# A change to a kernel

A Trainium2 kernel in Tile. Each change is traced through the code before it is run; then its result is given, and at the end why.

## The inputs

The reference program's inputs, by name, type and shape:

~~~text
x: float32 [16, 128, 256]
ctx_1024: float32 [16, 128, 256]
g_xattn: float32 [1]
g_ffn: float32 [1]
L0_xattn_wq: float32 [256, 256]
L0_xattn_bq: float32 [256]
L0_xattn_wk: float32 [256, 256]
L0_xattn_bk: float32 [256]
L0_xattn_wv: float32 [256, 256]
L0_xattn_bv: float32 [256]
L0_xattn_wo: float32 [256, 256]
L0_xattn_bo: float32 [256]
L0_ffn_ln_gamma: float32 [256]
L0_ffn_ln_beta: float32 [256]
L0_ffn_Wr: float32 [8, 256]
L0_ffn_W12: float32 [8, 2048, 256]
L0_ffn_W3: float32 [8, 256, 1024]
~~~

## The kernel

This version passes the check below.

~~~python
from contextlib import ExitStack
import concourse.bass as bass
import concourse.tile as tile
from concourse import mybir
from concourse.masks import make_identity
from concourse._compat import with_exitstack
F32 = mybir.dt.float32
BF16 = mybir.dt.bfloat16
I32 = mybir.dt.int32
AF = mybir.ActivationFunctionType
ALU = mybir.AluOpType
AX = mybir.AxisListType
PSUM = bass.MemoryType.PSUM
PE = mybir.EngineType.PE
ACT = mybir.EngineType.Activation
DVE = mybir.EngineType.DVE
DRAM = bass.MemoryType.DRAM
P = 128
D = 256
DC = D // P
NB = 16
NT = NB * P
GB = 4
NG = NB // GB
GT = GB * P
H = 16
HD = D // H
NS = 4
E = 8
K = 2
FF = 1024
FC = FF // P
CAP = 640
CT = CAP // P
NA = E * CT
NW = CT - 1
BANK = 512
ROW = D + E + 1
LN_EPS = 1e-5
CLAMP = 10000.0
MASKED = -1e30
@with_exitstack
def flamingo_block(
    ctx: ExitStack,
    tc: tile.TileContext,
    x: bass.AP,
    ctxT: bass.AP,
    g_xattn: bass.AP,
    g_ffn: bass.AP,
    wqT: bass.AP,
    bq: bass.AP,
    wkT: bass.AP,
    bk: bass.AP,
    wvT: bass.AP,
    bv: bass.AP,
    woT: bass.AP,
    bo: bass.AP,
    gamma: bass.AP,
    beta: bass.AP,
    wrT: bass.AP,
    w12T: bass.AP,
    w3T: bass.AP,
    out: bass.AP,
):
    nc = tc.nc
    const = ctx.enter_context(tc.tile_pool(name="const", bufs=1))
    dram = ctx.enter_context(tc.tile_pool(name="dram", bufs=1, space=DRAM))
    wpool = ctx.enter_context(tc.tile_pool(name="wpool", bufs=2))
    slot_d = dram.tile([E * CAP + K * NT, ROW], F32, name="slot_d")
    acc_d = dram.tile([NT + P, D], F32, name="acc_d")
    xs = []
    ctxs = []
    def load_group(g):
        xg = const.tile([P, GB, D], F32, name=f"x_{g}")
        nc.sync.dma_start(xg, x[g * GB : (g + 1) * GB].rearrange("b t d -> t b d"))
        xs.append(xg)
        cg = const.tile([P, DC, GT], F32, name=f"ctx_{g}")
        nc.sync.dma_start(
            cg, ctxT[:, g * GT : (g + 1) * GT].rearrange("(c p) t -> p c t", p=P)
        )
        ctxs.append(cg)
    def load_square(src, name):
        t = const.tile([P, DC, D], F32, name=name)
        nc.sync.dma_start(t, src.rearrange("(c p) o -> p c o", p=P))
        return t
    def load_col(src, name):
        t = const.tile([P, DC], F32, name=name)
        with nc.allow_non_contiguous_dma(reason="one bias per partition"):
            nc.scalar.dma_start(t, src.rearrange("(c p) -> p c", p=P))
        return t
    def load_row(src, name, n=D):
        t = const.tile([P, n], F32, name=name)
        nc.scalar.dma_start(t, src.partition_broadcast(P))
        return t
    load_group(0)
    wk_sb = load_square(wkT, "wk_sb")
    wq_sb = load_square(wqT, "wq_sb")
    wv_sb = load_square(wvT, "wv_sb")
    wo_sb = load_square(woT, "wo_sb")
    wr_sb = const.tile([P, DC, E], F32, name="wr_sb")
    nc.sync.dma_start(wr_sb, wrT.rearrange("(c p) e -> p c e", p=P))
    bk_sb = load_col(bk, "bk_sb")
    bq_sb = load_col(bq, "bq_sb")
    bv_sb = load_col(bv, "bv_sb")
    bo_sb = load_row(bo, "bo_sb")
    ga_sb = load_row(gamma, "ga_sb")
    be_sb = load_row(beta, "be_sb")
    gx_sb = load_row(g_xattn, "gx_sb", 1)
    gf_sb = load_row(g_ffn, "gf_sb", 1)
    for g in range(1, NG):
        load_group(g)
    ident = const.tile([P, P], F32, name="ident")
    make_identity(nc, ident)
    ident_b = const.tile([P, P], BF16, name="ident_b")
    nc.vector.tensor_copy(ident_b, ident)
    causal = const.tile([P, 4, P], BF16, name="causal")
    nc.gpsimd.memset(causal, 0.0)
    nc.gpsimd.affine_select(
        out=causal,
        in_=causal,
        compare_op=ALU.is_ge,
        fill=MASKED,
        base=0,
        pattern=[[0, 4], [-1, P]],
        channel_multiplier=1,
    )
    lower = const.tile([P, P], F32, name="lower")
    nc.gpsimd.memset(lower, 1.0)
    nc.gpsimd.affine_select(
        out=lower,
        in_=lower,
        compare_op=ALU.is_gt,
        fill=0.0,
        base=0,
        pattern=[[1, P]],
        channel_multiplier=-1,
    )
    ones = const.tile([P, P], F32, name="ones")
    nc.gpsimd.memset(ones, 1.0)
    iota_i = const.tile([P, E], I32, name="iota_i")
    nc.gpsimd.iota(iota_i, pattern=[[1, E]], base=0, channel_multiplier=0)
    iota_f = const.tile([P, E], F32, name="iota_f")
    nc.vector.tensor_copy(iota_f, iota_i)
    tok_i = const.tile([P, NB], I32, name="tok_i")
    nc.gpsimd.iota(tok_i, pattern=[[P, NB]], base=0, channel_multiplier=1)
    tok_f = const.tile([P, NB], F32, name="tok_f")
    nc.vector.tensor_copy(tok_f, tok_i)
    zrow = const.tile([P, ROW], F32, name="zrow")
    nc.gpsimd.memset(zrow, 0.0)
    nc.vector.tensor_scalar(
        zrow[:, ROW - 1 : ROW], tok_f[:, 0:1], float(NT), None, ALU.add
    )
    nc.sync.dma_start(
        slot_d[0 : E * CAP, :].rearrange("(a p) r -> p a r", p=P),
        zrow.unsqueeze(1).to_broadcast([P, NA, ROW]),
    )
    nc.sync.dma_start(acc_d[NT : NT + P, :], zrow[:, 0:D])
    def load_expert(e):
        w12 = wpool.tile([P, DC, 2 * FF], F32, tag="w12", name=f"w12_{e}")
        for c in range(DC):
            nc.sync.dma_start(w12[:, c, :], w12T[e, c * P : (c + 1) * P, :])
        w3 = wpool.tile([P, FC, D], F32, tag="w3", name=f"w3_{e}")
        nc.sync.dma_start(w3, w3T[e].rearrange("(c p) d -> p c d", p=P))
        return w12, w3
    weights = {0: load_expert(0), 1: load_expert(1)}
    past_i = const.tile([P, K, NB], I32, name="past_i")
    nc.gpsimd.iota(
        past_i, pattern=[[P, K], [K * P, NB]], base=E * CAP + 1, channel_multiplier=1
    )
    past = const.tile([P, K, NB], F32, name="past")
    nc.vector.tensor_copy(past, past_i)
    first = const.tile([P, E], F32, name="first")
    nc.vector.tensor_scalar(first, iota_f, float(CAP), 1.0, ALU.mult, ALU.add)
    rev = const.tile([P, E], F32, name="rev")
    nc.vector.tensor_scalar(rev, iota_f, -1.0, float(E), ALU.mult, ALU.add)
    sofar = const.tile([P, E], F32, name="sofar")
    nc.vector.memset(sofar, 0.0)
    par = const.tile([P, 2], F32, name="par")
    idv = ident.rearrange("p (s a j) -> p s a j", s=NS, a=2)
    for a in range(2):
        nc.vector.tensor_reduce(par[:, a : a + 1], idv[:, :, a, :], AX.XY, ALU.add)
    minus_half = const.tile([P, GB], F32, name="minus_half")
    nc.gpsimd.memset(minus_half, -0.5)
    tgx = const.tile([P, 1], F32, name="tgx")
    nc.scalar.activation(tgx, gx_sb, AF.Tanh)
    tgf = const.tile([P, 1], F32, name="tgf")
    nc.scalar.activation(tgf, gf_sb, AF.Tanh)
    bkp = const.tile([P, DC, 2], F32, name="bkp")
    for a in range(2):
        nc.vector.tensor_scalar(bkp[:, :, a], bk_sb, par[:, a : a + 1], None, ALU.mult)
    bqs = const.tile([P, DC], F32, name="bqs")
    nc.vector.tensor_scalar(bqs, bq_sb, HD**-0.5, None, ALU.mult)
    bvb = const.tile([P, DC, P], F32, name="bvb")
    nc.vector.tensor_copy(bvb, bv_sb.unsqueeze(2).to_broadcast([P, DC, P]))
    bog = const.tile([P, D], F32, name="bog")
    vps = []
    for i in range(2):
        vp = const.tile([P, GB, H, 2 * HD], F32, name=f"vp_{i}")
        nc.gpsimd.memset(vp, 0.0)
        vps.append(vp)
    sel = const.tile([H, DC, NS, 2, HD], F32, name="sel")
    nc.gpsimd.memset(sel, 0.0)
    for oc in range(DC):
        nc.gpsimd.affine_select(
            out=sel[:, oc, :, :, :],
            in_=sel[:, oc, :, :, :],
            compare_op=ALU.not_equal,
            fill=1.0,
            base=-2 * oc,
            pattern=[[-2 * DC, NS], [-1, 2], [0, HD]],
            channel_multiplier=1,
        )
    logits = const.tile([P, NB, E], F32, name="logits")
    ysbs = []
    for i in range(2):
        ysb = const.tile([P, CT, D], F32, name=f"ysb_{i}")
        nc.gpsimd.memset(ysb, 0.0)
        ysbs.append(ysb)
    slot = const.tile([P, K, NB], I32, name="slot")
    width = const.tile([1, E], I32, name="width")
    with tc.tile_pool(name="grp", bufs=2) as grp, tc.tile_pool(
        name="wk", bufs=2
    ) as wk, tc.tile_pool(name="small", bufs=4) as small, tc.tile_pool(
        name="ps_s", bufs=3, space=PSUM
    ) as ps_s, tc.tile_pool(name="ps_m", bufs=2, space=PSUM) as ps_m:
        xns, keos, xnTs, qTs, xn2s = {}, {}, {}, {}, {}
        def unit_k(g, oc):
            xg, cg = xs[g], ctxs[g]
            if oc == 0:
                st = small.tile([P, GB, 6], F32, tag="st", name=f"st_{g}")
                mv = small.tile([P, GB, 2], F32, tag="mv", name=f"mv_{g}")
                for i in range(GB):
                    nc.vector.bn_stats(st[:, i, :], xg[:, i, :])
                    nc.vector.bn_aggr(mv[:, i, :], st[:, i, :])
                ve = small.tile([P, GB], F32, tag="ve", name=f"ve_{g}")
                nc.vector.tensor_scalar(ve, mv[:, :, 1], LN_EPS, None, ALU.add)
                rs = small.tile([P, GB], F32, tag="rs", name=f"rs_{g}")
                nc.gpsimd.tensor_tensor(rs, ve, minus_half, ALU.pow)
                xn = grp.tile([P, GB, D], F32, tag="xn", name=f"xn_{g}", bufs=1)
                for b in range(GB):
                    nc.vector.tensor_scalar(
                        xn[:, b, :],
                        xg[:, b, :],
                        mv[:, b, 0:1],
                        rs[:, b : b + 1],
                        ALU.subtract,
                        ALU.mult,
                    )
                    nc.gpsimd.tensor_tensor(xg[:, b, :], xg[:, b, :], bog, ALU.add)
                xns[g] = xn
                keos[g] = grp.tile([P, DC, GB, 2, P], F32, tag="keo", name=f"keo_{g}")
            pk = ps_m.tile([P, GT], F32, tag="m", name=f"pk_{g}_{oc}")
            for c in range(DC):
                nc.tensor.matmul(
                    pk,
                    lhsT=wk_sb[:, c, oc * P : (oc + 1) * P],
                    rhs=cg[:, c, :],
                    start=(c == 0),
                    stop=(c == DC - 1),
                )
            for a in range(2):
                nc.scalar.activation(
                    keos[g][:, oc, :, a, :],
                    pk.rearrange("p (b t) -> p b t", b=GB),
                    AF.Identity,
                    bias=bkp[:, oc, a : a + 1],
                    scale=par[:, a : a + 1],
                )
        def unit_t(g):
            xnTs[g] = grp.tile([P, DC, GT], F32, tag="xnT", name=f"xnT_{g}", bufs=1)
            for c in range(DC):
                pt = ps_m.tile([P, GT], F32, tag="m", name=f"pt_{g}_{c}")
                for b in range(GB):
                    nc.tensor.transpose(
                        pt[:, b * P : (b + 1) * P],
                        xns[g][:, b, c * P : (c + 1) * P],
                        ident,
                    )
                nc.scalar.copy(xnTs[g][:, c, :], pt)
            qTs[g] = grp.tile([P, DC, GT], F32, tag="qT", name=f"qT_{g}")
        def unit_q(g, oc):
            pq = ps_m.tile([P, GT], F32, tag="m", name=f"pq_{g}_{oc}")
            for c in range(DC):
                nc.tensor.matmul(
                    pq,
                    lhsT=wq_sb[:, c, oc * P : (oc + 1) * P],
                    rhs=xnTs[g][:, c, :],
                    start=(c == 0),
                    stop=(c == DC - 1),
                )
            nc.scalar.activation(
                qTs[g][:, oc, :],
                pq,
                AF.Identity,
                bias=bqs[:, oc : oc + 1],
                scale=HD**-0.5,
            )
        def unit_v(g, bs):
            cg, vp = ctxs[g], vps[g % 2]
            vpv = vp.rearrange("p b (k a) (h d) -> p b k a h d", a=2, h=2)
            for b in bs:
                pv = ps_m.tile([P, D], F32, tag="m", name=f"pv_{g}_{b}")
                for c in range(DC):
                    nc.tensor.matmul(
                        pv,
                        lhsT=cg[:, c, b * P : (b + 1) * P],
                        rhs=wv_sb[:, c, :],
                        start=(c == 0),
                        stop=(c == DC - 1),
                    )
                pvv = pv.rearrange("p (k a d) -> p k a d", a=2, d=HD)
                for a in range(2):
                    nc.scalar.copy(vpv[:, b, :, a, a, :], pvv[:, :, a, :])
        def unit_bias():
            pbv = ps_m.tile([P, D], F32, tag="m", name="pbv")
            for c in range(DC):
                nc.tensor.matmul(
                    pbv,
                    lhsT=bvb[:, c, :],
                    rhs=wo_sb[:, c, :],
                    start=(c == 0),
                    stop=(c == DC - 1),
                )
            nc.vector.tensor_tensor(bog, pbv, bo_sb, ALU.add)
            nc.vector.tensor_scalar(bog, bog, tgx[:, 0:1], None, ALU.mult)
        def scores(t):
            g, b = divmod(t, GB)
            qT, keo = qTs[g], keos[g]
            pss = []
            for q in range(2):
                psc = ps_s.tile([P, 2, 2 * DC, P], F32, tag="s", name=f"ps_{t}_{q}")
                for i in range(2):
                    nc.tensor.matmul(
                        psc[:, i, :, :], lhsT=ident_b, rhs=causal, start=True, stop=False
                    )
                pss.append(psc)
            for oc in range(DC):
                for s in range(NS):
                    rows = slice(32 * s, 32 * s + 32)
                    nc.tensor.matmul(
                        pss[s // 2][:, s % 2, 2 * oc : 2 * oc + 2, :],
                        lhsT=qT[rows, oc, b * P : (b + 1) * P],
                        rhs=keo[rows, oc, b, :, :],
                        start=False,
                        stop=(oc == DC - 1),
                    )
            prs = []
            sm = small.tile([P, 2, 2, 2 * DC], F32, tag="sm", name=f"sm_{t}")
            for q in range(2):
                mx = small.tile([P, 2, 2 * DC], F32, tag="mx", name=f"mx_{t}_{q}")
                nc.vector.tensor_reduce(mx, pss[q], AX.X, ALU.max, negate=True)
                pr = wk.tile([P, 2, 2 * DC, P], F32, tag="pr", name=f"pr_{t}_{q}", bufs=4)
                for i in range(2):
                    for j in range(2 * DC):
                        nc.scalar.activation(
                            pr[:, i, j, :],
                            pss[q][:, i, j, :],
                            AF.Exp,
                            bias=mx[:, i, j : j + 1],
                        )
                nc.vector.tensor_reduce(sm[:, q, :, :], pr, AX.X, ALU.add)
                prs.append(pr)
            rd = small.tile([P, H], F32, tag="rd", name=f"rd_{t}")
            nc.vector.reciprocal(rd, sm.rearrange("p q i j -> p (q i j)"))
            return prs, rd
        def turned(t, q, prs):
            ppt = ps_s.tile([P, 2, 2 * DC, P], F32, tag="s", name=f"pp_{t}_{q}")
            for i in range(2):
                for j in range(2 * DC):
                    nc.tensor.transpose(ppt[:, i, j, :], prs[0][q][:, i, j, :], ident)
            prT = wk.tile([P, 2, 2 * DC, P], F32, tag="prT", name=f"prT_{t}_{q}", bufs=3)
            nc.scalar.copy(prT, ppt)
            return prT
        def weighted(t, prTs, rd):
            g, b = divmod(t, GB)
            vp = vps[g % 2]
            prd = ps_m.tile([H, P], F32, tag="m", name=f"prd_{t}")
            nc.tensor.transpose(prd, rd, ident)
            rdT = wk.tile([H, P], F32, tag="rdT", name=f"rdT_{t}")
            nc.vector.tensor_copy(rdT, prd)
            po = ps_m.tile([P, 2, DC, P], F32, tag="m", name=f"po_{t}")
            for oc in range(DC):
                for a in range(2):
                    for s in range(NS):
                        h = oc * (H // DC) + 2 * s + a
                        nc.tensor.matmul(
                            po[32 * s : 32 * s + 32, 0, oc, :],
                            lhsT=vp[:, b, h, :],
                            rhs=prTs[s // 2][:, s % 2, 2 * oc + a, :],
                            start=(a == 0),
                            stop=(a == 1),
                        )
            return po, rdT
        def divided(t, po, rd):
            for oc in range(DC):
                nc.tensor.matmul(
                    po[:, 1, oc, :],
                    lhsT=sel[:, oc, :, :, :].rearrange("k s a d -> k (s a d)"),
                    rhs=rd,
                    start=True,
                    stop=True,
                )
            rb = wk.tile([P, DC, P], F32, tag="rb", name=f"rb_{t}")
            nc.scalar.copy(rb, po[:, 1, :, :])
            oT = wk.tile([P, DC, P], F32, tag="oT", name=f"oT_{t}")
            nc.vector.tensor_tensor(oT, po[:, 0, :, :], rb, ALU.mult)
            return oT
        def attended(t, oT):
            g, b = divmod(t, GB)
            x1 = xs[g][:, b, :]
            pp = ps_m.tile([P, D], F32, tag="m", name=f"pp_{t}")
            for c in range(DC):
                nc.tensor.matmul(
                    pp,
                    lhsT=oT[:, c, :],
                    rhs=wo_sb[:, c, :],
                    start=(c == 0),
                    stop=(c == DC - 1),
                )
            nc.vector.scalar_tensor_tensor(x1, pp, tgx[:, 0:1], x1, ALU.mult, ALU.add)
            st = small.tile([P, 6], F32, tag="st1", name=f"st1_{t}")
            nc.vector.bn_stats(st, x1)
            mv = small.tile([P, 2], F32, tag="mv1", name=f"mv1_{t}")
            nc.vector.bn_aggr(mv, st)
            ve = small.tile([P, 1], F32, tag="ve1", name=f"ve1_{t}")
            nc.vector.tensor_scalar(
                ve, mv[:, 1:2], 1.0 + LN_EPS, LN_EPS * LN_EPS, ALU.mult, ALU.add
            )
            rs = small.tile([P, 1], F32, tag="rs1", name=f"rs1_{t}")
            nc.gpsimd.tensor_tensor(rs, ve, minus_half[:, 0:1], ALU.pow)
            h2 = wk.tile([P, D], F32, tag="h2", name=f"h2_{t}")
            nc.vector.tensor_scalar(
                h2, x1, mv[:, 0:1], rs[:, 0:1], ALU.subtract, ALU.mult
            )
            if b == 0:
                xn2s[g] = grp.tile([P, GB, ROW], F32, tag="xn2", name=f"xn2_{g}")
                nc.gpsimd.tensor_copy(
                    xn2s[g][:, :, ROW - 1], tok_f[:, g * GB : (g + 1) * GB]
                )
            xn2 = xn2s[g]
            nc.gpsimd.tensor_tensor(h2, h2, ga_sb, ALU.mult)
            normed = nc.gpsimd.tensor_tensor(xn2[:, b, 0:D], h2, be_sb, ALU.add).ins
            if b == GB - 1:
                rows = slice(g * GT, (g + 1) * GT)
                nc.sync.dma_start(
                    acc_d[rows, :].rearrange("(b t) d -> t b d", t=P), xs[g]
                )
            return normed
        def facing(t):
            g, b = divmod(t, GB)
            pxt = ps_m.tile([P, DC, P], F32, tag="m", name=f"pxt_{t}")
            for c in range(DC):
                nc.tensor.transpose(
                    pxt[:, c, :], xn2s[g][:, b, c * P : (c + 1) * P], ident
                )
            x2T = wk.tile([P, DC, P], F32, tag="x2T", name=f"x2T_{t}")
            nc.scalar.copy(x2T, pxt)
            return x2T
        def routed(t, x2T):
            pl = ps_m.tile([P, E], F32, tag="m", name=f"pl_{t}")
            for c in range(DC):
                nc.tensor.matmul(
                    pl,
                    lhsT=x2T[:, c, :],
                    rhs=wr_sb[:, c, :],
                    start=(c == 0),
                    stop=(c == DC - 1),
                )
            nc.vector.tensor_scalar(
                logits[:, t, :], pl, CLAMP, -CLAMP, ALU.min, ALU.max
            )
        def units(g):
            if g == NG:
                return [lambda: None] * 8
            return [
                lambda: unit_k(g, 0),
                lambda: unit_k(g, 1),
                lambda: unit_t(g),
                lambda: unit_q(g, 0),
                lambda: unit_q(g, 1),
                lambda: unit_v(g, (0, 1)),
                lambda: None,
                lambda: unit_v(g, (2, 3)),
            ]
        def chosen(t0, n):
            def rt(name, shape=(P, GB, E)):
                t = small.tile(list(shape), F32, tag=name, name=f"{name}_{t0}", bufs=2)
                return t[:, :, 0:n, :] if len(shape) == 4 else t[:, 0:n]
            def over_e(v):
                return v.unsqueeze(2).to_broadcast([P, n, E])
            revs = rev.unsqueeze(1).to_broadcast([P, n, E])
            lg = logits[:, t0 : t0 + n, :]
            lmax = rt("lmax", (P, GB))
            nc.vector.tensor_reduce(lmax, lg, AX.X, ALU.max)
            z = rt("z")
            nc.vector.tensor_tensor(z, lg, over_e(lmax), ALU.subtract)
            probs = rt("probs")
            nc.scalar.activation(probs, z, AF.Exp)
            oh = rt("oh", (P, K, GB, E))
            mark = rt("mark")
            nc.vector.scalar_tensor_tensor(mark, z, 0.0, revs, ALU.is_equal, ALU.mult)
            top = rt("top", (P, GB))
            nc.vector.tensor_reduce(top, mark, AX.X, ALU.max)
            nc.vector.tensor_tensor(oh[:, 0], mark, over_e(top), ALU.is_equal)
            den = rt("den", (P, GB))
            nc.vector.tensor_reduce(den, probs, AX.X, ALU.add)
            nc.vector.tensor_scalar(den, den, 1e-12, None, ALU.add)
            nc.vector.reciprocal(den, den)
            nc.vector.tensor_tensor(probs, probs, over_e(den), ALU.mult)
            key = rt("key")
            nc.vector.tensor_scalar(key, probs, 0.0, -1e30, ALU.is_equal, ALU.mult)
            nc.vector.tensor_tensor(key, key, z, ALU.add)
            nc.vector.scalar_tensor_tensor(key, oh[:, 0], -1e32, key, ALU.mult, ALU.add)
            nc.vector.tensor_reduce(top, key, AX.X, ALU.max)
            nc.vector.tensor_tensor(mark, key, over_e(top), ALU.is_equal)
            nc.vector.tensor_tensor(mark, mark, revs, ALU.mult)
            nc.vector.tensor_reduce(top, mark, AX.X, ALU.max)
            nc.vector.tensor_tensor(oh[:, 1], mark, over_e(top), ALU.is_equal)
            used = rt("used")
            nc.vector.tensor_tensor(used, oh[:, 0], oh[:, 1], ALU.add)
            return t0, n, rt, probs, oh, used
        def placed(t0, n, rt, probs, oh, used):
            rank = ps_m.tile([P, GB, E], F32, tag="m", name=f"rank_{t0}")[:, 0:n, :]
            nc.tensor.matmul(rank, lhsT=lower, rhs=used, start=True, stop=False)
            for i in range(n):
                prev = sofar if i == 0 else used[:, i - 1, :]
                nc.tensor.matmul(
                    rank[:, i:n, :],
                    lhsT=ones,
                    rhs=prev.unsqueeze(1).to_broadcast([P, n - i, E]),
                    start=False,
                    stop=(i == n - 1),
                )
            place = rt("place")
            nc.vector.tensor_tensor(
                place, rank, first.unsqueeze(1).to_broadcast([P, n, E]), ALU.add
            )
            nc.vector.scalar_tensor_tensor(
                place, rank, float(CAP), place, ALU.is_lt, ALU.mult
            )
            own = rt("own", (P, K, GB, E))
            nc.vector.tensor_tensor(
                own, oh, place.unsqueeze(1).to_broadcast([P, K, n, E]), ALU.mult
            )
            at = small.tile([P, K, GB], F32, tag="at", name=f"at_{t0}")[:, :, 0:n]
            nc.vector.tensor_reduce(at, own, AX.X, ALU.add)
            off = small.tile([P, K, GB], F32, tag="off", name=f"off_{t0}")[:, :, 0:n]
            nc.vector.scalar_tensor_tensor(
                off, at, 0.0, past[:, :, t0 : t0 + n], ALU.is_equal, ALU.mult
            )
            nc.vector.scalar_tensor_tensor(
                slot[:, :, t0 : t0 + n], at, -1.0, off, ALU.add, ALU.add
            )
            nc.vector.scalar_tensor_tensor(
                probs, probs, tgf[:, 0:1], used, ALU.mult, ALU.mult
            )
            g, b = divmod(t0, GB)
            nc.vector.scalar_tensor_tensor(
                xn2s[g][:, b : b + n, D : D + E], place, 0.0, probs, ALU.is_gt, ALU.mult
            )
            sums = small.tile([P, E], F32, tag="sums", name=f"sums_{t0}")
            nc.vector.tensor_reduce(sums, used.rearrange("p n e -> p e n"), AX.X, ALU.add)
            nc.vector.tensor_tensor(sofar, sofar, sums, ALU.add)
        sent = []
        def send(t, k):
            g, b = divmod(t, GB)
            d = nc.gpsimd.indirect_dma_start(
                out=slot_d,
                out_offset=bass.IndirectOffsetOnAxis(ap=slot[:, k, t : t + 1], axis=0),
                in_=xn2s[g][:, b, :],
                in_offset=None,
            ).ins
            for o in sent:
                tc.declare_no_dep(d, o, reason="disjoint rows")
            sent.append(d)
        ROUTES = {5: (0, 4), 9: (4, 4), 13: (8, 4), 15: (12, 2), 16: (14, 1), 17: (15, 1)}
        with tc.manual_schedule(engines={PE}):
            unit_bias()
            todo = units(0)
            for i in range(5):
                todo[i]()
            prs = scores(0)
            todo[5]()
            todo[7]()
            pend, oT, routing = None, None, None
            waiting = []
            for t in range(NB + 2):
                if t % GB == 0 and t < NB:
                    todo = units(t // GB + 1)
                elif t == NB:
                    todo = units(NG)
                one, two = todo[2 * (t % GB) : 2 * (t % GB) + 2]
                if 1 <= t <= NB:
                    oT = divided(t - 1, *pend)
                if t + 1 < NB:
                    nxt = scores(t + 1)
                if t < NB:
                    prTs = [turned(t, 0, prs)]
                if 2 <= t:
                    x2T = facing(t - 2)
                one()
                if routing is not None:
                    placed(*routing)
                    waiting += [
                        (u, k) for u in range(routing[0], sum(routing[0:2])) for k in range(K)
                    ]
                    routing = None
                if t < NB:
                    prTs.append(turned(t, 1, prs))
                if 1 <= t <= NB:
                    normed = attended(t - 1, oT)
                if waiting:
                    with tc.issue_after(normed):
                        for _ in range(min(len(waiting), 3 if t < 14 else 4)):
                            send(*waiting.pop(0))
                if 2 <= t:
                    routed(t - 2, x2T)
                if t in ROUTES:
                    routing = chosen(*ROUTES[t])
                if t < NB:
                    pend = weighted(t, prTs, prs[1])
                two()
                if t + 1 < NB:
                    prs = nxt
            placed(*routing)
            for k in range(K):
                send(routing[0], k)
            assert not waiting
            count = ps_m.tile([P, E], F32, tag="m", name="count")
            nc.tensor.matmul(count, lhsT=ones, rhs=sofar, start=True, stop=True)
            over = small.tile([P, E], F32, name="over", bufs=1)
            nc.vector.tensor_scalar(over, count, float(2 * P), None, ALU.is_gt)
            for j in range(3, CT):
                nc.vector.scalar_tensor_tensor(
                    over, count, float(P * j), over, ALU.is_gt, ALU.add
                )
            nc.vector.tensor_copy(width, over[0:1, :])
    with tc.tile_pool(name="ffn", bufs=2) as ffn, tc.tile_pool(
        name="gat", bufs=3
    ) as gat, tc.tile_pool(
        name="pf_t", bufs=2, space=PSUM
    ) as pf_t, tc.tile_pool(name="pf_g", bufs=1, space=PSUM) as pf_g:
        def fill(e):
            rows = gat.tile([P, CT, ROW], F32, tag="rows", name=f"rows_{e}")
            src = slot_d[e * CAP : (e + 1) * CAP, :].rearrange("(s p) r -> p s r", p=P)
            if e == 0:
                for s in range(CT):
                    q = nc.sync if s % 2 == 0 else nc.scalar
                    d = q.dma_start(rows[:, s, :], src[:, s, :]).ins
                    for o in sent:
                        tc.add_manual_dep(
                            d,
                            o.name,
                            mybir.DependencyInfo(
                                mybir.DependencyClass.Sync, mybir.DependencyReason.DATA
                            ),
                            reason="a slot's row may come from any of these",
                        )
            else:
                nc.sync.dma_start(rows, src)
            tok = gat.tile([P, CT], I32, tag="tok", name=f"tok_{e}")
            nc.gpsimd.tensor_copy(tok, rows[:, :, ROW - 1])
            return rows, tok
        def turned(e, rows):
            bufT = ffn.tile([P, DC, CAP], F32, tag="bufT", name=f"bufT_{e}")
            for s in range(CT):
                pt = pf_t.tile([P, DC, P], F32, tag="t", name=f"pxr_{e}_{s}")
                for c in range(DC):
                    nc.tensor.transpose(
                        pt[:, c, :], rows[:, s, c * P : (c + 1) * P], ident
                    )
                nc.scalar.copy(bufT[:, :, s * P : (s + 1) * P], pt)
            return bufT
        gates, ups, sgs, pys = [], [], [], []
        for i in range(2):
            gates.append(pf_g.tile([P, BANK], F32, name=f"pg_{i}"))
            ups.append(pf_g.tile([P, BANK], F32, name=f"pu_{i}"))
            sgs.append(ffn.tile([P, BANK], F32, name=f"sg_{i}", bufs=1))
            pys.append(pf_g.tile([P, D], F32, name=f"py_{i}"))
        def up(w12, bufT, hT, m):
            n = m * P
            if n <= BANK:
                passes = ((0, n),)
            else:
                passes = ((0, n // 2), (n // 2, n))
            for lo, hi in passes:
                for f in range(FC):
                    pg, pu, sg = gates[f % 2], ups[f % 2], sgs[f % 2]
                    for ps, f0 in ((pg, f * P), (pu, FF + f * P)):
                        for c in range(DC):
                            nc.tensor.matmul(
                                ps[:, 0 : hi - lo],
                                lhsT=w12[:, c, f0 : f0 + P],
                                rhs=bufT[:, c, lo:hi],
                                start=(c == 0),
                                stop=(c == DC - 1),
                            )
                    nc.scalar.activation(sg[:, 0 : hi - lo], pg[:, 0 : hi - lo], AF.Silu)
                    nc.vector.tensor_tensor(
                        hT[:, f, lo:hi], pu[:, 0 : hi - lo], sg[:, 0 : hi - lo], ALU.mult
                    )
        def down(e, w3, hT, rows, left, ysb, s):
            py = pys[s % 2]
            for f in range(FC):
                nc.tensor.matmul(
                    py,
                    lhsT=hT[:, f, s * P : (s + 1) * P],
                    rhs=w3[:, f, :],
                    start=(f == 0),
                    stop=(f == FC - 1),
                )
            weight = rows[:, s, D + e : D + e + 1]
            if left is None:
                nc.vector.tensor_scalar(ysb[:, s, :], py, weight, None, ALU.mult)
            else:
                nc.vector.scalar_tensor_tensor(
                    ysb[:, s, :], py, weight, left[:, s, :], ALU.mult, ALU.add
                )
        def add(tok, ysb, s):
            nc.gpsimd.indirect_dma_start(
                out=acc_d,
                out_offset=bass.IndirectOffsetOnAxis(ap=tok[:, s : s + 1], axis=0),
                in_=ysb[:, s, :],
                in_offset=None,
                compute_op=ALU.add,
            )
        def fetch(tok):
            left = ffn.tile([P, CT, D], F32, name="left", bufs=1)
            for s in range(CT):
                nc.gpsimd.indirect_dma_start(
                    out=left[:, s, :],
                    out_offset=None,
                    in_=acc_d,
                    in_offset=bass.IndirectOffsetOnAxis(ap=tok[:, s : s + 1], axis=0),
                )
            return left
        rows_out = out.rearrange("b t d -> (b t) d")
        def write(tok, ysb, s):
            return nc.gpsimd.indirect_dma_start(
                out=rows_out,
                out_offset=bass.IndirectOffsetOnAxis(ap=tok[:, s : s + 1], axis=0),
                in_=ysb[:, s, :],
                in_offset=None,
                bounds_check=NT - 1,
                oob_is_err=False,
            )
        def load_width(e):
            ap = width[0:1, e : e + 1]
            return {
                PE: nc.tensor.value_load(ap, min_val=0, max_val=NW - 1),
                ACT: nc.scalar.value_load(ap, min_val=0, max_val=NW - 1),
                DVE: nc.vector.value_load(ap, min_val=0, max_val=NW - 1),
            }
        with tc.manual_schedule(engines={PE}):
            nw = load_width(0)
            tc.switch_hint(nw, NW, label="width_0")
            rows, tok = fill(0)
            bufT = turned(0, rows)
            nxt = fill(1)
            left = None
            for e in range(E):
                w12, w3 = weights.pop(e)
                hT = ffn.tile([P, FC, CAP], F32, tag="hT", name=f"hT_{e}")
                ysb = ysbs[e % 2]
                for case in tc.Switch(nw, NW, hint=f"width_{e}"):
                    up(w12, bufT, hT, case + 2)
                    for s in range(2, case + 2):
                        down(e, w3, hT, rows, left, ysb, s)
                if e + 1 < E:
                    nw = load_width(e + 1)
                    tc.switch_hint(nw, NW, label=f"width_{e + 1}")
                    bufT = turned(e + 1, nxt[0])
                for s in range(2):
                    down(e, w3, hT, rows, left, ysb, s)
                if e + 1 < E:
                    if e + 2 < E:
                        weights[e + 2] = load_expert(e + 2)
                        after = fill(e + 2)
                    for s in (2, 3, 4, 0, 1):
                        add(tok, ysb, s)
                    if e + 2 == E:
                        parts = 4
                        n = NT // parts
                        for i in range(parts):
                            nc.sync.dma_start(
                                rows_out[i * n : (i + 1) * n, :],
                                acc_d[i * n : (i + 1) * n, :],
                            )
                        left = fetch(nxt[1])
                    rows, tok = nxt
                    nxt = after
                else:
                    last = []
                    for s in (2, 3, 4, 0, 1):
                        w = write(tok, ysb, s).ins
                        for o in last:
                            tc.declare_no_dep(w, o, reason="disjoint rows")
                        last.append(w)
def _laid_out(inputs):
    import numpy as np
    a = {name: np.asarray(v) for name, v in inputs.items()}
    c = np.ascontiguousarray
    return [
        ("x", c(a["x"])),
        ("ctxT", c(a["ctx_1024"].reshape(NT, D).T)),
        ("g_xattn", c(a["g_xattn"])),
        ("g_ffn", c(a["g_ffn"])),
        ("wqT", c(a["L0_xattn_wq"].T)),
        ("bq", c(a["L0_xattn_bq"])),
        ("wkT", c(a["L0_xattn_wk"].T)),
        ("bk", c(a["L0_xattn_bk"])),
        ("wvT", c(a["L0_xattn_wv"].T)),
        ("bv", c(a["L0_xattn_bv"])),
        ("woT", c(a["L0_xattn_wo"].T)),
        ("bo", c(a["L0_xattn_bo"])),
        ("gamma", c(a["L0_ffn_ln_gamma"])),
        ("beta", c(a["L0_ffn_ln_beta"])),
        ("wrT", c(a["L0_ffn_Wr"].T)),
        ("w12T", c(a["L0_ffn_W12"].transpose(0, 2, 1))),
        ("w3T", c(a["L0_ffn_W3"].transpose(0, 2, 1))),
    ]
def kernel(**inputs):
    import concourse.bacc as _bacc
    import concourse.tile as _tile
    from concourse import mybir as _mybir
    from concourse.bass_utils import run_bass_kernel_spmd as _run
    nc = _bacc.Bacc("TRN2", target_bir_lowering=False, num_devices=1)
    arrays, args = {}, []
    for name, a in _laid_out(inputs):
        arrays[f"in_{name}_dram"] = a
        args.append(
            nc.dram_tensor(
                f"in_{name}_dram", a.shape, _mybir.dt.from_np(a.dtype), kind="ExternalInput"
            ).ap()
        )
    args.append(
        nc.dram_tensor("out_0_dram", (NB, P, D), _mybir.dt.float32, kind="ExternalOutput").ap()
    )
    with _tile.TileContext(nc) as tc:
        flamingo_block(tc, *args)
    r = _run(nc, [arrays], core_ids=[0])
    return r.results[0]["out_0_dram"]
~~~

## The check

Each version is built for the chip and then run in the instruction-level simulator with its race detector on. The run must end, and the outputs must be finite and agree with the reference within bounds. A version can fail by a data race, a semaphore race, a deadlock, NaN or inf, wrong values, a read of memory that it has not written, or a refusal by the build. The simulator fills memory that was never written with NaN and refuses most reads of bytes that still belong to an earlier tile. Tile gives a tile its slot at its first write; tiles of one tag take their slots in the order in which the code first writes them, while other ready work may be reordered; a deadlock over slots is found when the kernel is built.

## Change 1, to the kernel above

~~~diff
--- before.py
+++ after.py
@@ -221,33 +221,40 @@
     with tc.tile_pool(name="grp", bufs=2) as grp, tc.tile_pool(
         name="wk", bufs=2
     ) as wk, tc.tile_pool(name="small", bufs=4) as small, tc.tile_pool(
-        name="ps_s", bufs=3, space=PSUM
-    ) as ps_s, tc.tile_pool(name="ps_m", bufs=2, space=PSUM) as ps_m:
+        name="ps_s", bufs=2, space=PSUM
+    ) as ps_s, tc.tile_pool(name="ps_t", bufs=1, space=PSUM) as ps_t, tc.tile_pool(name="ps_m", bufs=2, space=PSUM) as ps_m:
         xns, keos, xnTs, qTs, xn2s = {}, {}, {}, {}, {}
+        def measured(g, bs):
+            n = len(bs)
+            st = small.tile([P, n, 6], F32, tag=f"st{n}", name=f"st_{g}_{bs[0]}")
+            mv = small.tile([P, n, 2], F32, tag=f"mv{n}", name=f"mv_{g}_{bs[0]}")
+            for i, b in enumerate(bs):
+                nc.vector.bn_stats(st[:, i, :], xs[g][:, b, :])
+                nc.vector.bn_aggr(mv[:, i, :], st[:, i, :])
+            ve = small.tile([P, n], F32, tag=f"ve{n}", name=f"ve_{g}_{bs[0]}")
+            nc.vector.tensor_scalar(ve, mv[:, :, 1], LN_EPS, None, ALU.add)
+            rs = small.tile([P, n], F32, tag=f"rs{n}", name=f"rs_{g}_{bs[0]}")
+            nc.gpsimd.tensor_tensor(rs, ve, minus_half[:, 0:n], ALU.pow)
+            return mv, rs
+        def normed_x(g, bs, mv, rs):
+            xg = xs[g]
+            if bs[0] == 0:
+                xns[g] = grp.tile([P, GB, D], F32, tag="xn", name=f"xn_{g}", bufs=1)
+            for i, b in enumerate(bs):
+                nc.vector.tensor_scalar(
+                    xns[g][:, b, :],
+                    xg[:, b, :],
+                    mv[:, i, 0:1],
+                    rs[:, i : i + 1],
+                    ALU.subtract,
+                    ALU.mult,
+                )
+        def biased(g, bs):
+            for b in bs:
+                nc.gpsimd.tensor_tensor(xs[g][:, b, :], xs[g][:, b, :], bog, ALU.add)
         def unit_k(g, oc):
-            xg, cg = xs[g], ctxs[g]
+            cg = ctxs[g]
             if oc == 0:
-                st = small.tile([P, GB, 6], F32, tag="st", name=f"st_{g}")
-                mv = small.tile([P, GB, 2], F32, tag="mv", name=f"mv_{g}")
-                for i in range(GB):
-                    nc.vector.bn_stats(st[:, i, :], xg[:, i, :])
-                    nc.vector.bn_aggr(mv[:, i, :], st[:, i, :])
-                ve = small.tile([P, GB], F32, tag="ve", name=f"ve_{g}")
-                nc.vector.tensor_scalar(ve, mv[:, :, 1], LN_EPS, None, ALU.add)
-                rs = small.tile([P, GB], F32, tag="rs", name=f"rs_{g}")
-                nc.gpsimd.tensor_tensor(rs, ve, minus_half, ALU.pow)
-                xn = grp.tile([P, GB, D], F32, tag="xn", name=f"xn_{g}", bufs=1)
-                for b in range(GB):
-                    nc.vector.tensor_scalar(
-                        xn[:, b, :],
-                        xg[:, b, :],
-                        mv[:, b, 0:1],
-                        rs[:, b : b + 1],
-                        ALU.subtract,
-                        ALU.mult,
-                    )
-                    nc.gpsimd.tensor_tensor(xg[:, b, :], xg[:, b, :], bog, ALU.add)
-                xns[g] = xn
                 keos[g] = grp.tile([P, DC, GB, 2, P], F32, tag="keo", name=f"keo_{g}")
             pk = ps_m.tile([P, GT], F32, tag="m", name=f"pk_{g}_{oc}")
             for c in range(DC):
@@ -258,26 +265,33 @@
                     start=(c == 0),
                     stop=(c == DC - 1),
                 )
-            for a in range(2):
-                nc.scalar.activation(
-                    keos[g][:, oc, :, a, :],
-                    pk.rearrange("p (b t) -> p b t", b=GB),
-                    AF.Identity,
-                    bias=bkp[:, oc, a : a + 1],
-                    scale=par[:, a : a + 1],
-                )
+            def evict():
+                for a in range(2):
+                    nc.scalar.activation(
+                        keos[g][:, oc, :, a, :],
+                        pk.rearrange("p (b t) -> p b t", b=GB),
+                        AF.Identity,
+                        bias=bkp[:, oc, a : a + 1],
+                        scale=par[:, a : a + 1],
+                    )
+            return evict
         def unit_t(g):
             xnTs[g] = grp.tile([P, DC, GT], F32, tag="xnT", name=f"xnT_{g}", bufs=1)
+            pts = []
             for c in range(DC):
                 pt = ps_m.tile([P, GT], F32, tag="m", name=f"pt_{g}_{c}")
+                pts.append(pt)
                 for b in range(GB):
                     nc.tensor.transpose(
                         pt[:, b * P : (b + 1) * P],
                         xns[g][:, b, c * P : (c + 1) * P],
                         ident,
                     )
-                nc.scalar.copy(xnTs[g][:, c, :], pt)
             qTs[g] = grp.tile([P, DC, GT], F32, tag="qT", name=f"qT_{g}")
+            def evict():
+                for c in range(DC):
+                    nc.scalar.copy(xnTs[g][:, c, :], pts[c])
+            return evict
         def unit_q(g, oc):
             pq = ps_m.tile([P, GT], F32, tag="m", name=f"pq_{g}_{oc}")
             for c in range(DC):
@@ -288,18 +302,21 @@
                     start=(c == 0),
                     stop=(c == DC - 1),
                 )
-            nc.scalar.activation(
-                qTs[g][:, oc, :],
-                pq,
-                AF.Identity,
-                bias=bqs[:, oc : oc + 1],
-                scale=HD**-0.5,
-            )
+            def evict():
+                nc.scalar.activation(
+                    qTs[g][:, oc, :],
+                    pq,
+                    AF.Identity,
+                    bias=bqs[:, oc : oc + 1],
+                    scale=HD**-0.5,
+                )
+            return evict
         def unit_v(g, bs):
             cg, vp = ctxs[g], vps[g % 2]
             vpv = vp.rearrange("p b (k a) (h d) -> p b k a h d", a=2, h=2)
+            pvs = {}
             for b in bs:
-                pv = ps_m.tile([P, D], F32, tag="m", name=f"pv_{g}_{b}")
+                pvs[b] = pv = ps_m.tile([P, D], F32, tag="m", name=f"pv_{g}_{b}")
                 for c in range(DC):
                     nc.tensor.matmul(
                         pv,
@@ -308,9 +325,12 @@
                         start=(c == 0),
                         stop=(c == DC - 1),
                     )
-                pvv = pv.rearrange("p (k a d) -> p k a d", a=2, d=HD)
-                for a in range(2):
-                    nc.scalar.copy(vpv[:, b, :, a, a, :], pvv[:, :, a, :])
+            def evict():
+                for b in bs:
+                    pvv = pvs[b].rearrange("p (k a d) -> p k a d", a=2, d=HD)
+                    for a in range(2):
+                        nc.scalar.copy(vpv[:, b, :, a, a, :], pvv[:, :, a, :])
+            return evict
         def unit_bias():
             pbv = ps_m.tile([P, D], F32, tag="m", name="pbv")
             for c in range(DC):
@@ -344,30 +364,37 @@
                         start=False,
                         stop=(oc == DC - 1),
                     )
-            prs = []
+            mxs, prs = [], []
             sm = small.tile([P, 2, 2, 2 * DC], F32, tag="sm", name=f"sm_{t}")
             for q in range(2):
                 mx = small.tile([P, 2, 2 * DC], F32, tag="mx", name=f"mx_{t}_{q}")
                 nc.vector.tensor_reduce(mx, pss[q], AX.X, ALU.max, negate=True)
-                pr = wk.tile([P, 2, 2 * DC, P], F32, tag="pr", name=f"pr_{t}_{q}", bufs=4)
-                for i in range(2):
-                    for j in range(2 * DC):
-                        nc.scalar.activation(
-                            pr[:, i, j, :],
-                            pss[q][:, i, j, :],
-                            AF.Exp,
-                            bias=mx[:, i, j : j + 1],
-                        )
-                nc.vector.tensor_reduce(sm[:, q, :, :], pr, AX.X, ALU.add)
+                mxs.append(mx)
+            return pss, mxs, prs, sm
+        def exponents(t, q, lo, hi, sc):
+            pss, mxs, prs, sm = sc
+            if lo == 0:
+                pr = wk.tile([P, 2, 2 * DC, P], F32, tag="pr", name=f"pr_{t}_{q}", bufs=3)
                 prs.append(pr)
+            for h in range(lo, hi):
+                i, j = divmod(h, 2 * DC)
+                nc.scalar.activation(
+                    prs[q][:, i, j, :],
+                    pss[q][:, i, j, :],
+                    AF.Exp,
+                    bias=mxs[q][:, i, j : j + 1],
+                )
+        def summed(t, q, sc):
+            nc.vector.tensor_reduce(sc[3][:, q, :, :], sc[2][q], AX.X, ALU.add)
+        def inverted(t, sc):
             rd = small.tile([P, H], F32, tag="rd", name=f"rd_{t}")
-            nc.vector.reciprocal(rd, sm.rearrange("p q i j -> p (q i j)"))
-            return prs, rd
-        def turned(t, q, prs):
-            ppt = ps_s.tile([P, 2, 2 * DC, P], F32, tag="s", name=f"pp_{t}_{q}")
+            nc.vector.reciprocal(rd, sc[3].rearrange("p q i j -> p (q i j)"))
+            return rd
+        def turned(t, q, sc):
+            ppt = ps_t.tile([P, 2, 2 * DC, P], F32, tag="t", name=f"pp_{t}_{q}")
             for i in range(2):
                 for j in range(2 * DC):
-                    nc.tensor.transpose(ppt[:, i, j, :], prs[0][q][:, i, j, :], ident)
+                    nc.tensor.transpose(ppt[:, i, j, :], sc[2][q][:, i, j, :], ident)
             prT = wk.tile([P, 2, 2 * DC, P], F32, tag="prT", name=f"prT_{t}_{q}", bufs=3)
             nc.scalar.copy(prT, ppt)
             return prT
@@ -428,12 +455,16 @@
             )
             rs = small.tile([P, 1], F32, tag="rs1", name=f"rs1_{t}")
             nc.gpsimd.tensor_tensor(rs, ve, minus_half[:, 0:1], ALU.pow)
+            return mv, rs
+        def scaled(t, mv, rs):
+            g, b = divmod(t, GB)
+            x1 = xs[g][:, b, :]
             h2 = wk.tile([P, D], F32, tag="h2", name=f"h2_{t}")
             nc.vector.tensor_scalar(
                 h2, x1, mv[:, 0:1], rs[:, 0:1], ALU.subtract, ALU.mult
             )
             if b == 0:
-                xn2s[g] = grp.tile([P, GB, ROW], F32, tag="xn2", name=f"xn2_{g}")
+                xn2s[g] = grp.tile([P, GB, ROW], F32, tag="xn2", name=f"xn2_{g}", bufs=3)
                 nc.gpsimd.tensor_copy(
                     xn2s[g][:, :, ROW - 1], tok_f[:, g * GB : (g + 1) * GB]
                 )
@@ -471,7 +502,7 @@
             )
         def units(g):
             if g == NG:
-                return [lambda: None] * 8
+                return [lambda: lambda: None] * 8
             return [
                 lambda: unit_k(g, 0),
                 lambda: unit_k(g, 1),
@@ -479,7 +510,7 @@
                 lambda: unit_q(g, 0),
                 lambda: unit_q(g, 1),
                 lambda: unit_v(g, (0, 1)),
-                lambda: None,
+                lambda: lambda: None,
                 lambda: unit_v(g, (2, 3)),
             ]
         def chosen(t0, n):
@@ -574,54 +605,87 @@
                 tc.declare_no_dep(d, o, reason="disjoint rows")
             sent.append(d)
         ROUTES = {5: (0, 4), 9: (4, 4), 13: (8, 4), 15: (12, 2), 16: (14, 1), 17: (15, 1)}
-        with tc.manual_schedule(engines={PE}):
+        with tc.manual_schedule(engines={PE, ACT, DVE}):
+            todo = units(0)
+            for i in range(2):
+                todo[i]()()
+            every = list(range(GB))
+            normed_x(0, every, *measured(0, every))
+            for i in range(2, 5):
+                todo[i]()()
+            sc = scores(0)
             unit_bias()
-            todo = units(0)
-            for i in range(5):
-                todo[i]()
-            prs = scores(0)
-            todo[5]()
-            todo[7]()
-            pend, oT, routing = None, None, None
+            biased(0, every)
+            exponents(0, 0, 0, H // 2, sc)
+            summed(0, 0, sc)
+            exponents(0, 1, 0, H // 2, sc)
+            todo[5]()()
+            normed_x(1, every, *measured(1, every))
+            biased(1, every)
+            todo[7]()()
+            pend, routing = None, None
             waiting = []
             for t in range(NB + 2):
-                if t % GB == 0 and t < NB:
-                    todo = units(t // GB + 1)
-                elif t == NB:
-                    todo = units(NG)
+                if t % GB == 0:
+                    todo = units(min(t // GB + 1, NG))
                 one, two = todo[2 * (t % GB) : 2 * (t % GB) + 2]
-                if 1 <= t <= NB:
+                now, nxt = t < NB, t + 1 < NB
+                back = 1 <= t <= NB
+                if now:
+                    summed(t, 1, sc)
+                    rd = inverted(t, sc)
+                if back:
                     oT = divided(t - 1, *pend)
-                if t + 1 < NB:
-                    nxt = scores(t + 1)
-                if t < NB:
-                    prTs = [turned(t, 0, prs)]
+                if nxt:
+                    scn = scores(t + 1)
+                if now:
+                    prTs = [turned(t, 0, sc)]
+                if routing is not None and not now:
+                    placed(*routing)
                 if 2 <= t:
                     x2T = facing(t - 2)
-                one()
+                if back:
+                    norm = attended(t - 1, oT)
                 if routing is not None:
-                    placed(*routing)
+                    if now:
+                        placed(*routing)
                     waiting += [
                         (u, k) for u in range(routing[0], sum(routing[0:2])) for k in range(K)
                     ]
                     routing = None
-                if t < NB:
-                    prTs.append(turned(t, 1, prs))
-                if 1 <= t <= NB:
-                    normed = attended(t - 1, oT)
+                if nxt:
+                    exponents(t + 1, 0, 0, H // 4, scn)
+                evict = one()
+                evict()
+                ahead = t >= 1 and t - 1 < GB * (NG - 2)
+                if ahead:
+                    g, b = divmod(t - 1, GB)
+                    mv_rs = measured(g + 2, [b])
+                if now:
+                    prTs.append(turned(t, 1, sc))
+                if back:
+                    normed = scaled(t - 1, *norm)
                 if waiting:
                     with tc.issue_after(normed):
                         for _ in range(min(len(waiting), 3 if t < 14 else 4)):
                             send(*waiting.pop(0))
                 if 2 <= t:
                     routed(t - 2, x2T)
+                if now:
+                    pend = weighted(t, prTs, rd)
+                if nxt:
+                    exponents(t + 1, 0, H // 4, H // 2, scn)
+                    summed(t + 1, 0, scn)
+                if ahead:
+                    normed_x(g + 2, [b], *mv_rs)
+                    biased(g + 2, [b])
                 if t in ROUTES:
                     routing = chosen(*ROUTES[t])
-                if t < NB:
-                    pend = weighted(t, prTs, prs[1])
-                two()
-                if t + 1 < NB:
-                    prs = nxt
+                evict = two()
+                if nxt:
+                    exponents(t + 1, 1, 0, H // 2, scn)
+                    sc = scn
+                evict()
             placed(*routing)
             for k in range(K):
                 send(routing[0], k)
~~~

### Trace

1. Hunks in order.
 - Pools: `ps_s` 3→2 bufs, new `ps_t` (tag t, bufs 1).
 - `measured`, `normed_x` and `biased` replace the block in `unit_k`; tags are `st{n}`, `mv{n}`, `ve{n}`, `rs{n}`.
 - `unit_k/t/q/v` return `evict` closures.
 - `scores` is split into scores, `exponents`, `summed` and `inverted`; pr goes 4→3 bufs.
 - `turned` uses ps_t.
 - `attended` is split, with `scaled` added; xn2 goes 2→3 bufs.
 - `units` returns nested lambdas.
 - The driver is reordered, and `manual_schedule` now covers PE, ACT and DVE.

2. PSUM. A score tile is [P,2,4,128] F32 = 4096 B, 2 banks. ps_s takes 2×2 = 4 banks, ps_t 2, ps_m 2×1 = 2. The sum is 8, as many as the Trainium skill's PSUM page gives.

3. SBUF, per partition, 32 B padding.
 - const: x and ctx 32768, squares 8192, rows 3072, ident/ident_b/causal/lower/ones 2816, zrow 1088, bvb and bog 2048, vp 16384, sel 1024, logits 512, ysb 10240. That is 78144, plus small items 1120, giving 79264.
 - wpool: 49152.
 - grp: 4096+16384+4096+8192+3×4256 = 45536.
 - wk: 12288+12288+1024+4×2048 = 33792.
 - small: about 5088.
 - Total 212832, against 224−16 KiB, about 208 KiB (SBUF page). The change adds 4256−4096 = 160 B. It fits, narrowly.

4. Do the tags `st1`, `mv1`, `ve1`, `rs1` collide? `measured(g,[b])` with n=1 yields the same tags as `attended`. Sizes match after padding. In trip t, `norm` and `mv_rs` are both live, two of 4 slots, and both are consumed before the trip ends. Sharing only rotates slots.

5. Can scores(t+1) get its two ps_s slots? They hold scores(t). The last readers are `exponents(t, 1, 0, H // 2)`, placed on ACT at the end of trip t−1 (in the prologue for t=0), and the mx reduces before them. Neither needs anything later on PE, so PE only waits.

6. ps_t, one slot: `turned(t,0)` is followed in its own body by `nc.scalar.copy(prT, ppt)`. `turned(t,1)` waits for that copy. On ACT the preceding items are rb, exponents(t,1) and older evictions, all fed by earlier PE work. No cycle. prT has 3 slots, and weighted(t−1) released the earlier pair.

7. pr with 3 slots. In trip t, pr_t_0 and pr_t_1 are live and pr_{t+1}_0 takes the third. pr_{t+1}_1 needs pr_t_0 freed: its readers are summed(t,0) in trip t−1 and turned(t,0) early in trip t on PE. Both precede. For t=0 the prologue uses two slots, then a third, then reuse after turned(0,0). The exponent ranges are 0:4 and 4:8 for q=0, 0:8 for q=1, so all eight heads of each half are written before `summed`.

8. Tag m with two slots, the delicate one. After weighted(t), po_t stays live until divided(t) in trip t+1. At t=2 (also 6, 10) `two` is `unit_v(g,(0,1))`, which now writes pv_0 and pv_1 before any eviction. With po in one slot, does pv_1 wait for ever? It needs pv_0's slot, freed by the ACT copies for b=0 in `evict`. Those copies read pvs[0] only and come before the b=1 copies. Ahead of them on ACT stands exponents(3,1), which needs scores(3), mx and pr_2_0, all from earlier PE and DVE work. ACT reaches the copy, the slot opens, PE goes on. A stall, not a cycle.

9. `unit_t` takes both m slots at once. It is `one` at t=1, 5, 9. By then po is freed by rb and oT, pxt by the x2T copy, pp by the `scalar_tensor_tensor`, rank by `place` and its second reader. All are emitted earlier and depend on earlier PE items, so pt_0 and pt_1 both get slots. In the prologue two m slots also suffice: pk tiles are evicted first.

10. DVE in order: summed(t,1), inverted, oT, mx reduces, attended, placed, measured, h2, routed, rdT, summed(t+1,0), normed_x, chosen. ACT: rb, prT0, x2T, four exponents, evict, prT1, four more, probs, exponents q=1, evict. Could summed(t+1,0) hold ACT back? The ACT items before its inputs need mx and PE results only. `probs` needs z, and DVE's `den` needs `probs`; both follow in compatible order. h2 needs the GpSimd pow, whose input `ve` is earlier on DVE. No loop appears.

11. xn has one buffer. xn_1 is written in the prologue after unit_t(0). At t=1, `one` = unit_t(1) reads xn_1, and later in that trip normed_x(2,[0]) opens xn_2 (t−1=0 gives g=0, b=0). Blocks 1, 2, 3 come at t=2, 3, 4; unit_t(2) reads at t=5. xn_3 fills at t=5..8, read at t=9. `ahead` ends with t=8, so every block is written before its read.

12. Is the bias added exactly once and after the statistics? biased(0) follows unit_bias, which writes bog; biased(1) is in the prologue; groups 2 and 3 get one block per trip. normed_x reads xs earlier in program order than biased writes it, and Tile orders the pair. attended(0) at t=1 and attended(8) at t=9 come after. xn excludes the bias, as before.

13. Readers of q, k, v: scores(4) at t=3 needs qT_1, whose last part is unit_q(1,1) at t=2. weighted(4) at t=4 needs vp_1, evicted at t=2 and t=3. vp_0 is rewritten at t=6, after weighted(3).

14. xn2: facing(t−2) reads the block scaled in trip t−1; facing(15) at t=17 follows scaled(15) at t=16. Sends for group 0 run at t=6..8, with three slots never reclaimed early. At t=16 and 17 `placed` moves before facing; routing comes from the preceding trip, and logits 14 and 15 are routed at 16 and 17 before `chosen`. Pending sends: 4 and 4 at t=14, 15, then 4 at 16, 2 at 17, so the assert holds. At t=17 `normed` remains from t=16.

15. Closures: `lambda: lambda: None` satisfies `one()` then `evict()`. `todo` at t=12 and t=16 is `units(NG)`. `pow` with `minus_half[:, 0:n]` is SBUF only on GpSimd, legal there.

16. Weighing: the riskiest new access is pv_1 in `unit_v` while po holds the other slot; the b=0 copy coming first in `evict`, needing nothing from pv_1, closes it. The tight SBUF sum is the remaining doubt. No fault follows from the steps, so a pass is forecast.

Verdict before the run: it passes the check (chance of passing: 83 in 100).

### Result

The version passed the check. It also gave the right result on a Trainium2 chip.

## Why change 1 passed

A near version read memory that it had not written, or went out of bounds:

~~~text
RuntimeError: Attempt to read data for sbuf tensor bog_173 (id: 53) accessed memory that's uninitialized
~~~

From that version to this one:

~~~diff
--- before.py
+++ after.py
@@ -250,5 +250,7 @@
                     ALU.mult,
                 )
-                nc.gpsimd.tensor_tensor(xg[:, b, :], xg[:, b, :], bog, ALU.add)
+        def biased(g, bs):
+            for b in bs:
+                nc.gpsimd.tensor_tensor(xs[g][:, b, :], xs[g][:, b, :], bog, ALU.add)
         def unit_k(g, oc):
             cg = ctxs[g]
@@ -614,4 +616,5 @@
             sc = scores(0)
             unit_bias()
+            biased(0, every)
             exponents(0, 0, 0, H // 2, sc)
             summed(0, 0, sc)
@@ -619,4 +622,5 @@
             todo[5]()()
             normed_x(1, every, *measured(1, every))
+            biased(1, every)
             todo[7]()()
             pend, routing = None, None
@@ -654,7 +658,7 @@
                 evict = one()
                 evict()
-                ahead = t >= 2 and t - 2 < GB * (NG - 2)
+                ahead = t >= 1 and t - 1 < GB * (NG - 2)
                 if ahead:
-                    g, b = divmod(t - 2, GB)
+                    g, b = divmod(t - 1, GB)
                     mv_rs = measured(g + 2, [b])
                 if now:
@@ -675,4 +679,5 @@
                 if ahead:
                     normed_x(g + 2, [b], *mv_rs)
+                    biased(g + 2, [b])
                 if t in ROUTES:
                     routing = chosen(*ROUTES[t])
~~~

The easiest place to break is the first use of `bog`. Change 1 moves `unit_bias()`, its only writer, from the head of the driver to after `sc = scores(0)`, while `normed_x(0, every, *measured(0, every))` stays earlier. The version holds because `normed_x` no longer touches `bog`: the add into `xs[g]` sits in `biased`, and `biased(0, every)` is called directly after `unit_bias()`. Groups 1, 2 and 3 call `biased` later still.

In the near version the line `nc.gpsimd.tensor_tensor(xg[:, b, :], xg[:, b, :], bog, ALU.add)` stands inside `normed_x`, so group 0 reads `bog` before any instruction has written it. A dependency tracker can order a read only after a write issued before it. The simulator's message names `bog_173` as uninitialized, which fits that read. The rule comes from the check: memory must be written before it is read. The original kernel had the add in `unit_k`, but called `unit_bias()` first. The diff also starts `ahead` one trip earlier: with `t >= 2`, block 3 of group 2 would be normalised at t=5 after `unit_t(2)` in that trip reads it, a second fault that this message does not report.

That the later statistics are unharmed follows from the code: `measured` and `normed_x` of each block precede its `biased`. The near version on a chip: not run.

The trace in hindsight. The forecast was right. Step 12 decided it: "biased(0) follows unit_bias, which writes bog" names a call that the near version lacks. The last step ranked `pv_1` as riskiest instead, a different doubt. The recounts agree: 8 PSUM banks, 212832 B against about 208 KiB, and the last `ahead` trip at t=8. The result settles the narrow SBUF fit and the slot wait of `pv_1` beside `po`; both build and run. Step 8 rested on a freed slot being taken whichever one it is, which the printed code does not show.

To carry over. When a change moves the block that writes a constant tile later, list every read of that tile in program order, helper bodies included, and check that each stands after the write.
